# A change to a kernel

A Trainium2 kernel in raw Bass for eight cores. Each change is traced through the code before it is run; then its result is given, and at the end why.

## The inputs

From the reference program:

~~~python
kernel_name = 'mk_adaln_d1_jaxref_2048_d9c8e3'
def setup_inputs(seed: int = 0):
    np.random.seed(seed)
    _w = jnp.asarray
    def _L0_attn_setup():
        import math
        import jax, jax.numpy as jnp
        import numpy as np
        HID = 2048
        H = 16
        HKV = 8
        D = HID // H
        F = D
        SEQ = 2048
        BATCH = 2
        THETA = 10000.0
        def _rotate_half(x):
            x1, x2 = (x[..., :x.shape[-1] // 2], x[..., x.shape[-1] // 2:])
            return jnp.concatenate((-x2, x1), axis=-1)
        def _softmax_kernel(x, R):
            n = jnp.sqrt(jnp.sum(x * x, axis=-1, keepdims=True))
            x = x / jnp.maximum(n, 1e-06)
            p = jnp.einsum('...d,ed->...e', x, R)
            feats = jnp.concatenate([jnp.sin(p), jnp.cos(p)], axis=-1)
            return feats / math.sqrt(F)
        key = jax.random.key(seed)
        ks = jax.random.split(key, 10)
        s = lambda k, shape, scale=0.02: jax.random.normal(k, shape, dtype=jnp.float32) * scale
        return {'hidden_states': jax.random.normal(ks[0], (BATCH, SEQ, HID), dtype=jnp.float32), 'Wq': s(ks[1], (HID, HID)), 'bq': s(ks[2], (HID,)), 'Wk': s(ks[3], (HKV * D, HID)), 'bk': s(ks[4], (HKV * D,)), 'Wv': s(ks[5], (HKV * D, HID)), 'bv': s(ks[6], (HKV * D,)), 'Wo': s(ks[7], (HID, HID)), 'bo': s(ks[8], (HID,)), 'rand_matrix': jax.random.normal(ks[9], (F // 2, D), dtype=jnp.float32)}
    _L0_attn_in = _L0_attn_setup()
    def _L0_ffn_setup():
        import jax, jax.numpy as jnp
        import numpy as np
        DIM = 2048
        HID = 1024
        E = 8
        K = 2
        SHID = HID * 1
        INIT = 0.02
        key = jax.random.key(seed)
        ks = jax.random.split(key, 9)
        return {'x': jax.random.normal(ks[0], (2, 1024, DIM), jnp.float32), 'expert_bias': jnp.zeros((E,), jnp.float32), 'gate_w': jax.random.normal(ks[1], (E, DIM), jnp.float32) * INIT, 'w1': jax.random.normal(ks[2], (E, HID, DIM), jnp.float32) * INIT, 'w2': jax.random.normal(ks[3], (E, DIM, HID), jnp.float32) * INIT, 'w3': jax.random.normal(ks[4], (E, HID, DIM), jnp.float32) * INIT, 'sw1': jax.random.normal(ks[5], (SHID, DIM), jnp.float32) * INIT, 'sw2': jax.random.normal(ks[6], (DIM, SHID), jnp.float32) * INIT, 'sw3': jax.random.normal(ks[7], (SHID, DIM), jnp.float32) * INIT}
    _L0_ffn_in = _L0_ffn_setup()
    _L0_c = _w((lambda *s: np.random.randn(*s).astype(np.float32) * 0.05)(4, 2048))
    _L0_wmod = _w((lambda *s: np.random.randn(*s).astype(np.float32) * 0.05)(2048, 6 * 2048) * (2048 ** -0.5))
    _d = {
        "L0_attn_hidden_states": _L0_attn_in["hidden_states"],
        "L0_attn_Wq": _L0_attn_in["Wq"],
        "L0_attn_bq": _L0_attn_in["bq"],
        "L0_attn_Wk": _L0_attn_in["Wk"],
        "L0_attn_bk": _L0_attn_in["bk"],
        "L0_attn_Wv": _L0_attn_in["Wv"],
        "L0_attn_bv": _L0_attn_in["bv"],
        "L0_attn_Wo": _L0_attn_in["Wo"],
        "L0_attn_bo": _L0_attn_in["bo"],
        "L0_attn_rand_matrix": _L0_attn_in["rand_matrix"],
        "L0_ffn_expert_bias": _L0_ffn_in["expert_bias"],
        "L0_ffn_gate_w": _L0_ffn_in["gate_w"],
        "L0_ffn_w1": _L0_ffn_in["w1"],
        "L0_ffn_w2": _L0_ffn_in["w2"],
        "L0_ffn_w3": _L0_ffn_in["w3"],
        "L0_ffn_sw1": _L0_ffn_in["sw1"],
        "L0_ffn_sw2": _L0_ffn_in["sw2"],
        "L0_ffn_sw3": _L0_ffn_in["sw3"],
        "L0_c": _L0_c,
        "L0_wmod": _L0_wmod,
    }
    _x0 = _d["L0_attn_hidden_states"]
    _d["L0_attn_hidden_states"] = jax.random.normal(jax.random.fold_in(jax.random.key(seed), 1), (4, 2048, 2048), dtype=_x0.dtype)
    del _x0
    return _d
~~~

## The kernel

This version passes the check below. Parts that the changes do not touch are left out, as marked.

~~~python
import contextlib
import numpy as np
import concourse.bass as bass
import concourse.mybir as mybir
from concourse.bass_utils import run_bass_kernel_spmd
F32 = mybir.dt.float32
BF16 = mybir.dt.bfloat16
I32 = mybir.dt.int32
U32 = mybir.dt.uint32
AF = mybir.ActivationFunctionType
ALU = mybir.AluOpType
AX = mybir.AxisListType
# ... lines 13 to 16 left out
S = 2048
# ... lines 18 to 28 left out
def _prep(inputs):
# ... lines 30 to 59 left out
    shared["ebias"] = f32(inputs["L0_ffn_expert_bias"]).reshape(1, 8)
    shared["rt"] = R.T.copy()
    shared["bqc"] = np.ascontiguousarray(f32(inputs["L0_attn_bq"]).reshape(16, 128).T)
    shared["bkc"] = np.ascontiguousarray(f32(inputs["L0_attn_bk"]).reshape(8, 128).T)
    shared["bv"] = f32(inputs["L0_attn_bv"]).reshape(1, 1024)
    shared["bo"] = f32(inputs["L0_attn_bo"]).reshape(1, 2048)
    shared["ident"] = np.eye(128, dtype=np.float32)
# ... lines 67 to 73 left out
    num = np.zeros((128, 80), np.float32)
    num[:, 0:8] = 8.0 - np.arange(8)
    num[:, 8:16] = 128.0 * np.arange(8)
    num[:, 16:38] = 128.0 * np.arange(1, 23)
    num[:, 38:61] = np.arange(23)
    num[:, 61:77] = np.arange(16) % 8
    num[:, 77] = np.arange(128)
    shared["num"] = num
# ... lines 82 to 93 left out
    for core in range(8):
# ... lines 95 to 99 left out
        m["crowp"] = np.ascontiguousarray(c[b].reshape(NIC, 128).T)
# ... lines 101 to 104 left out
NB = 23
GROUPS = [(0, 12), (12, 23)]
WAVES = [(0, 4), (4, 8), (8, 12), (16, 20), (20, 23), (12, 16)]
SETS = [(0, 4), (4, 8), (8, 12), (12, 16), (16, 20), (20, 23)]
NDN = 14
NY = 8
NO = 4
SET_OPS = [0, 1, 2, 3, 4, 6, 8]
BLOCKS = [("wkt", 0), ("wkt", 1), ("wqt", 0), ("wqt", 1),
# ... lines 114 to 126 stand in the diff
NORM_STEP = {78: 0, 80: 1, 82: 2, 84: 3, 86: 4, 89: 5, 92: 6, 96: 7}
LAST = 100
def qk_unit(s):
    if 0 <= s < 32:
        return s
    if 48 <= s < 64:
        return s - 16
    return None
# ... lines 135 to 140 left out
def row_ops(i):
    return sum(4 if MODS[k] // 4 in (2, 5) else 1 for k in range(8, i))
def col_ops(i):
    return sum(3 if MODS[k] // 4 == 1 else 2 for k in range(i))
# ... lines 145 to 160 left out
def _build():
    nc = bass.Bass("TRN2", target_bir_lowering=False)
    dram = {}
    for name, shape in [
        ("xin", [TOWN, D]), ("xown", [TOWN, D]), ("crowp", [128, 16]),
        ("wqt", [4, 128, NIC, 512]), ("bqc", [128, 16]),
        ("wkt", [2, 128, NIC, 512]), ("bkc", [128, 8]),
        ("wvt", [2, 128, NIC, 512]), ("bv", [1, 1024]),
        ("wot", [4, 128, NIC, 512]), ("bo", [1, 2048]),
        ("wmod", [24, 128, NIC, 512]), ("rt", [128, 64]),
        ("wup", [8, NIC, 128, E, 256]), ("wdn", [4, 8, 128, E, 512]),
        ("tri", [128, 128]), ("num", [128, 80]), ("iota", [128, 128]),
        ("sw1i", [8, 128, NIC, 128]), ("sw3i", [8, 128, NIC, 128]),
        ("sw2i", [8, 128, D]),
        ("gwt", [128, 128]), ("ebias", [1, 8]),
        ("cost", [128, TOWN]), ("sint", [128, TOWN]),
        ("ident", [128, 128]), ("amask", [128, 128]), ("hot", [128, 7]), ("pick", [36, 4]),
    ]:
        dram[name] = nc.dram_tensor(name, shape, F32, kind="ExternalInput").ap()
# ... lines 180 to 186 left out
    with contextlib.ExitStack() as st:
        def sbuf(name, shape, dt):
            return st.enter_context(nc.sbuf_tensor(name, shape, dt))
        def sem(name):
            return st.enter_context(nc.semaphore(name))
# ... lines 192 to 197 left out
        R2 = at("R2", 128, [128, 16384], BF16)
# ... lines 199 to 204 left out
        identf = sbuf("identf", [128, 128], F32)
# ... lines 206 to 213 left out
        numb = sbuf("numb", [128, 80], F32)
# ... lines 215 to 217 left out
        invhl = sbuf("invhl", [128, 2048], BF16)
        hp = sbuf("hp", [128, 12], BF16)
        hot, pick = hp[:, 0:7], hp[0:36, 8:12]
        scolf = sbuf("scolf", [128, 16], F32)
        scol = sbuf("scol", [128, 16], BF16)
        cacol = sbuf("cacol", [128, 16], F32)
        sacol = sbuf("sacol", [128, 16], F32)
        bqc = sbuf("bqcol", [128, 16], F32)
        bkc = sbuf("bkcol", [128, 8], F32)
        bst = sbuf("bst", [128, 24], F32)
        lnc = sbuf("lnc", [128, 64], F32)
        few = sbuf("few", [128, 28], F32)
        gm, ebc, phase = few[:, 0:16], few[:, 16:24], few[:, 24:27]
        pb0 = st.enter_context(nc.psum_tensor("pb0", [128, 2048], F32))
# ... lines 232 to 243 stand in the diff
        col_v = sem("col_v")
        row_v = sem("row_v")
        mod_st = sem("mod_st")
        ln_v = sem("ln_v")
        ln_sqrt = sem("ln_sqrt")
        ln_norm = sem("ln_norm")
        ln_tr = sem("ln_tr")
        xt_a = sem("xt_a")
        xt_v = sem("xt_v")
        aff_a = sem("aff_a")
        aff_v = sem("aff_v")
        u_mm = sem("u_mm")
        u_ev = sem("u_ev")
        u_q = sem("u_q")
        n2_mm = sem("n2_mm")
# ... lines 259 to 326 left out
        rsf = RS[:]
        rsb = RS[:].bitcast(BF16)
        r34f = R34[:]
        r3b = R34[:, 0:8192].bitcast(BF16)
        r4f = R34[:, 8192:16384]
        r4b = R34[:, 8192:16384].bitcast(BF16)
        awb = AW[:]
        hT = R2[:]
# ... lines 335 to 340 stand in the diff
        vtok = r3b[:, 0:8192]
        outT = r3b
        gac = r4f[:, 0:2048]
        qc = [r4b[:, 4096 + i * 512:4096 + (i + 1) * 512] for i in range(7)]
        qs = [r4b[:, 7680 + i * 512:7680 + (i + 1) * 512] for i in range(7)]
        wturn = r4f[:, 5632:6144]
        qb = [r4b[:, 12288:12800], r4b[:, 12800:13312]]
        sq = [r4b[:, 13312:13824], r4b[:, 13824:14336]]
        turn = [r4f[:, 7168:7680], r4f[:, 7680:8192]]
        n2s = invhl[0:4, 1024:2048].bitcast(F32)
# ... lines 351 to 361 stand in the diff
        r2f = R2[:, 8192:16384].bitcast(F32)
        x1s = [rsf[:, 0:2048], rsf[:, 2048:4096], r2f[:, 0:2048], r2f[:, 2048:4096]]
        cb1 = rsf[:, 12288:14336]
        sb = rsf[:, 14336:16384]
        h2tok = invhl[:]
        h2T = rsb[:, 8192:24576]
        gsc, bi, eq, cand, o1, o2 = (modr[:, 64 * i:64 * (i + 1)] for i in range(6))
        selb = modr[:, 384:416].bitcast(BF16)
        rev8, c128, c128m, c23, tile16, lane = (
            numb[:, i:j] for i, j in
# ... lines 372 to 381 left out
        oneh, vals = trig[:], invhl[:, 0:16 * 5 * NB]
        slot3 = slots[:].rearrange("p (b c) -> p b c", c=2)
        hs = R2[:, 0:8192]
        xr = [r2f[:, 0:2048], r2f[:, 2048:4096]]
        sw2 = r3b
# ... lines 387 to 391 left out
        hb = ([R2[:, b * 1024:(b + 1) * 1024] for b in range(16)]
              + [awb[:, 14336:15360], awb[:, 15360:16384]]
              + [trig[:, 0:1024], trig[:, 1024:2048], invhl[:, 0:1024], invhl[:, 1024:2048]]
              + [modr[:].bitcast(BF16)])
        silu = [identf[:], ot[:].bitcast(F32)]
        htile = ([rowsA[:, 128 * i:128 * (i + 1)] for i in range(8)]
                 + [small[:, 128 * i:128 * (i + 1)] for i in range(4)])
        awf = AW[:].bitcast(F32)
        yt = [rsf[:, 12288 + 512 * i:12800 + 512 * i] for i in range(NY)]
        ya, yb, xq = ([awf[:, 1536 * i + 512 * j:1536 * i + 512 * (j + 1)] for i in range(NO)]
                      for j in range(3))
        gs = [awf[:, 6144:6656], awf[:, 6656:7168]]
        def slot(i):
            return awb[:, i * 2048:(i + 1) * 2048]
# ... lines 406 to 416 stand in the diff
                return kfeat.rearrange("p (g h j) -> p g h j", g=64, h=8)[
                    :, 32 * half:32 * half + 32, head, :]
# ... lines 419 to 437 stand in the diff
                    jb = MODS[i]
                    s.wait_ge(row_v, row_ops(i + 1))
                    s.dma_start(dmod[jb // 4:jb // 4 + 1, (jb % 4) * 512:(jb % 4 + 1) * 512],
                                mrow).then_inc(mod_st, 16)
                    if i == 11:
                        s.wait_ge(mod_st, 64)
                        s.wait_ge(u_mm, 1)
                        s.dma_start(gac, dmod[2:3, :].broadcast_to([128, D])).then_inc(gac_ld, 16)
                if 40 <= p < 48:
                    t = p - 40
                    s.wait_ge(u_ev, p + 1)
# ... lines 449 to 457 left out
            s.wait_ge(u_mm, 48)
            s.dma_start(iota, dram["iota"]).then_inc(iota_ld, 16)
            for t in range(4):
                if t == 0:
                    s.wait_ge(a_mm, 16)
                if t == 2:
                    s.wait_ge(u_mm, STEPS)
                s.dma_start(x1s[t], dram["xown"][t * 128:(t + 1) * 128, :]).then_inc(x1_ld[t], 16)
            s.wait_ge(mod_st, 16 * 16)
            s.wait_ge(po_mm, 32)
            s.dma_start(cb1, dmod[4:5, :].broadcast_to([128, D])).then_inc(cbs_ld, 16)
            s.dma_start(sb, dmod[3:4, :].broadcast_to([128, D])).then_inc(cbs_ld, 16)
            for t in range(8):
# ... lines 471 to 474 left out
                if t < 4:
                    s.wait_ge(xn_a, 4 * (t + 1))
                    s.wait_ge(x1_st[t], 16)
                    s.dma_start(x1s[t], dram["xown"][(t + 4) * 128:(t + 5) * 128, :]
# ... lines 479 to 481 left out
            s.dma_start(gb, dmod[5:6, :].broadcast_to([128, D])).then_inc(gb_ld, 16)
# ... lines 483 to 495 left out
            for p in range(4):
# ... lines 497 to 500 left out
                s.dma_start(gs[p % 2], dmod[5:6, p * 512:(p + 1) * 512].broadcast_to([128, 512])
                            ).then_inc(gs_ld[p % 2], 16)
                for b in range(NB):
                    n = p * NB + b
                    s.wait_ge(y_v, n + 1)
                    s.dma_start(yd[p][b * 128:(b + 1) * 128, :], yt[n % NY]).then_inc(y_st[n % NY], 16)
            for i in range(NO):
                s.wait_ge(out_st[i], 16 * (32 // NO))
        def sync_xr(s, t):
            s.wait_ge(x1_st[t % 4], 16 * (t // 4 + 1))
# ... lines 511 to 519 stand in the diff
        def load_blk(g, c):
            name, b = BLOCKS[c]
            dst, done, _ = blk_at[c]
            g.dma_start(dst.rearrange("p (c n) -> p c n", c=NIC), dram[name][b]).then_inc(done, 16)
        def load_wo(g, ob):
            g.dma_start(wo_blk[ob].rearrange("p (c n) -> p c n", c=NIC),
                        dram["wot"][ob]).then_inc(ld_wo[ob], 16)
        def pool_x1(g, w):
            t, ob = wo_tile(w)
            if ob == 0:
                g.wait_ge(x1_ld[t % 4], 16 * (t // 4 + 1))
            g.wait_ge(wo_v, w + 1)
            xsl = x1s[t % 4][:, ob * 512:(ob + 1) * 512]
            g.tensor_tensor(xsl, xsl, evt[w % 2], ALU.add).then_inc(x_add, 1)
        def pool_h2(g, t):
            if t:
                g.wait_ge(t2_mm, 2 * t)
                g.wait_ge(h2_st, 16 * t)
            else:
                g.wait_ge(iv_mm, 48)
            for k in range(4):
                cs = slice(512 * k, 512 * (k + 1))
# ... lines 542 to 547 stand in the diff
            g.dma_start(amaskb, dram["amask"]).then_inc(const_pool, 16)
            g.dma_start(trig[:, 0:1024], dram["cost"]).then_inc(const_pool, 16)
            g.dma_start(trig[:, 1024:2048], dram["sint"]).then_inc(const_pool, 16)
            g.dma_start(hot, dram["hot"]).then_inc(const_pool, 16)
            g.dma_start(pick, dram["pick"]).then_inc(const_pool, 16)
# ... lines 553 to 593 stand in the diff
            load_wo(g, 2)
            for p in range(STEPS, LAST):
                w = p - STEPS
                if w == 7:
                    g.wait_ge(f_sin, 48)
                    load_wo(g, 3)
                if w < 32:
                    pool_x1(g, w)
# ... lines 602 to 604 left out
        def load_sw(g, qi):
            par = qi % 2
            for w, (ld, up, src) in enumerate(((w1_ld, up1, "sw1i"), (w3_ld, up3, "sw3i"))):
# ... lines 608 to 610 left out
                g.dma_start(awb[:, c0:c0 + 4096].rearrange("p (c q n) -> p c q n", c=2, q=NIC),
                            dram[src][2 * qi:2 * qi + 2].rearrange("c p q n -> p c q n")
                            ).then_inc(ld[par], 16)
        def load_up(g, hc, k):
# ... lines 615 to 619 left out
            g.dma_start(ring[k][:].rearrange("p (e n) -> p e n", e=E), dram["wup"][hc, k]
                        ).then_inc(up_ld[k], 16)
        def load_dn(g, p, k):
# ... lines 623 to 625 left out
            g.dma_start(w2r[n % NDN][:].rearrange("p (e n) -> p e n", e=E), dram["wdn"][p, k]
# ... lines 627 to 646 left out
        def pool_moe(g):
# ... lines 648 to 650 left out
            g.dma_start(sw2.rearrange("p (c n) -> p c n", c=8),
                        dram["sw2i"].rearrange("c p n -> p c n")).then_inc(sw2_ld, 16)
# ... lines 653 to 688 left out
        def pe_ln(t, n):
            t.wait_ge(ln_norm, n + 1)
            for q in range(4):
                k = 4 * n + q
                if k >= 4:
                    t.wait_ge(xt_v if k % 2 else xt_a, (k - 4) // 2 + 1)
                for c in range(4):
                    ic = 4 * q + c
                    ins = t.transpose(P[2 + k % 4][:, c * 128:(c + 1) * 128],
                                      rsf[:, n * 2048 + ic * 128:n * 2048 + (ic + 1) * 128], identf[:])
                ins.then_inc(ln_tr, 1)
        def pe_mod_col(t, i):
            half, nth = mod_at(i)
            t.wait_ge(ld_s[half], 16 * nth)
            if i >= 2:
                t.wait_ge(col_v, col_ops(i - 1))
            for kc in range(NIC):
                ins = t.matmul(P[i % 2], scol[:, kc:kc + 1].broadcast_to([128, 128]),
                               slot_s[half][:, kc * 512:(kc + 1) * 512],
                               start=(kc == 0), stop=(kc == NIC - 1))
            ins.then_inc(mod_mm, 1)
        def pe_mod_row(t, i):
            half, nth = mod_at(i)
            t.wait_ge(ld_s[half], 16 * nth)
            t.wait_ge(row_v, row_ops(i))
            for kc in range(NIC):
                ins = t.matmul(P[7][0:1, :], scol[:, kc:kc + 1],
                               slot_s[half][:, kc * 512:(kc + 1) * 512],
                               start=(kc == 0), stop=(kc == NIC - 1))
            ins.then_inc(mod_mm, 1)
# ... lines 719 to 744 left out
            now = SCORES.get(p, [])
            if 1 <= pos <= len(now) - 1:
                pe_av(t, now[pos - 1])
            if pos < len(now):
                pe_score(t, now[pos])
        def pe_proj(t, p):
            c, u = divmod(p, 8)
            w, ld, nth = blk_at[c]
# ... lines 753 to 760 stand in the diff
            for ic in range(NIC):
                if is_v:
                    lhs = hT[:, ic * 1024 + u * 128:ic * 1024 + u * 128 + 128]
                    rhs = w[:, ic * 512:ic * 512 + 512]
# ... lines 765 to 770 stand in the diff
            if is_v:
                ins = t.matmul(P[p % 2], onesr[0:1], rowsA[0:1, (c - 4) * 512:(c - 3) * 512],
                               start=False, stop=True)
            ins.then_inc(u_mm, 1)
# ... lines 775 to 781 stand in the diff
                     start=(u == 0), stop=(u == 3)).then_inc(n2_mm, 1)
        def pe_inv(t, n):
            u, b = n % 4, n // 4
            t.wait_ge(b_v, 4 * b + 4)
            t.wait_ge(iv_ev, n)
            t.matmul(P[4], pick[:, u:u + 1].broadcast_to([36, 128]), inv[b % 2],
                     start=True, stop=True).then_inc(iv_mm, 1)
# ... lines 789 to 802 stand in the diff
                t.wait_ge(u_ev, STEPS)
            elif w == 2:
                t.wait_ge(row_v, row_ops(24))
            else:
                t.wait_ge(wo_v, w - 2)
            if w == 16:
                t.wait_ge(o_ev, 32)
            bank = P[(0, 1, 7)[w % 3]]
            for j in range(NIC):
                t.matmul(bank, outT[:, j * 1024 + tile * 128:j * 1024 + tile * 128 + 128],
# ... lines 813 to 818 stand in the diff
        def pe_ln2(t, n):
            t.wait_ge(h2_p, 4 * n + 4)
            if n:
                t.wait_ge(t2_ev, 2 * n)
            else:
                t.wait_ge(f_v, 3 * 48)
            for half in range(2):
                bank = P[3 + half].bitcast(BF16)
                for c in range(8):
                    ic = 8 * half + c
                    ins = t.transpose(bank[:, c * 128:(c + 1) * 128],
                                      h2tok[:, ic * 128:(ic + 1) * 128], identb[:])
                ins.then_inc(t2_mm, 1)
        def pe_gate(t, n):
# ... lines 833 to 835 left out
            for ic in range(NIC):
                ins = t.matmul(P[2][:, n * 8:(n + 1) * 8],
                               h2T[:, ic * 1024 + n * 128:ic * 1024 + n * 128 + 128],
                               gwtb[:, ic * 8:(ic + 1) * 8], start=(ic == 0), stop=(ic == NIC - 1))
            ins.then_inc(gate_mm, 1)
        def pe_up(t, ld, s, nth, pu, done):
            t.wait_ge(ld, 16 * nth)
            for ic in range(NIC):
                for th in range(2):
                    ins = t.matmul(pu[:, th * 512:(th + 1) * 512],
                                   slot(s)[:, ic * 128:(ic + 1) * 128],
                                   h2T[:, ic * 1024 + th * 512:ic * 1024 + (th + 1) * 512],
                                   start=(ic == 0), stop=(ic == NIC - 1))
            ins.then_inc(done, 1)
        def pe_hg(t, order, n):
# ... lines 851 to 853 left out
            for half in range(2):
# ... lines 855 to 858 left out
                for c in range(8):
                    ic = 8 * half + c
                    ins = t.transpose(bank[:, c * 128:(c + 1) * 128],
                                      hg[b][:, ic * 128:(ic + 1) * 128], identb[:])
                ins.then_inc(hg_mm, 1)
        def pe_set(t, n):
# ... lines 865 to 867 left out
            if n >= 2:
                m, r = divmod(n - 2, 6)
                t.wait_ge(hb_ev, m * SET_OPS[6] + SET_OPS[r + 1])
            else:
                t.wait_ge(hg_ev, 2 * NB)
            bank = P[6 + n % 2].bitcast(BF16)
            for b in range(b0, b1):
                ins = t.transpose(bank[:, (b - b0) * 128:(b - b0 + 1) * 128],
# ... lines 876 to 888 stand in the diff
            for p in range(LAST):
                if qk_unit(p - 6) is not None:
                    pe_inv(t, qk_unit(p - 6))
                if p < STEPS:
                    pe_proj(t, p)
                elif p < STEPS + 32:
                    pe_wo(t, p - STEPS)
                if qk_unit(p - 1) is not None:
                    pe_norm2(t, qk_unit(p - 1))
                if qk_unit(p - 6) is not None:
                    pe_feat(t, qk_unit(p - 6))
                if p in MOD_STEP:
                    pe_mod_row(t, MOD_STEP[p])
# ... lines 902 to 932 left out
            for q in range(32):
                tile, ob = divmod(q, 4)
                if q >= 4:
                    t.wait_ge(sd_g, q - 3)
                for hc in range(8):
                    ins = t.matmul(P[q % 4], hs[:, hc * 1024 + tile * 128:hc * 1024 + tile * 128 + 128],
                                   sw2[:, hc * 2048 + ob * 512:hc * 2048 + ob * 512 + 512],
# ... lines 940 to 950 left out
            for hc in range(8):
                off = pe_offsets(t, regs, hc, 1792)
                for g, (b0, b1) in enumerate(GROUPS):
                    for k in range(NIC):
# ... lines 955 to 958 left out
                        for b in range(b0, b1):
# ... lines 960 to 970 left out
                            elif g == 1 and b == NB - 1:
# ... lines 972 to 1025 left out
        def act_affine(s, q):
            s.wait_ge(col_v, col_ops(5 + q))
# ... lines 1028 to 1030 left out
            for ic in (4 * q, 4 * q + 1):
                s.activation(hT[:, ic * 1024:(ic + 1) * 1024], r34f[:, ic * 1024:(ic + 1) * 1024],
                             AF.Identity, bias=sacol[:, ic:ic + 1],
                             scale=cacol[:, ic:ic + 1]).then_inc(aff_a, 1)
# ... lines 1035 to 1039 left out
            s.copy(outT.rearrange("p (j h g) -> p j h g", j=16, h=16)[
                       :, :, 8 * half:8 * half + 8, 4 * i:4 * i + 4],
                   P[6].rearrange("p (g h j) -> p j h g", g=4, h=8)).then_inc(o_ev, 1)
        def act_proj(s, p):
            c, u = divmod(p, 8)
            s.wait_ge(u_mm, p + 1)
            if c in (4, 5):
                s.copy(vtok[:, u * 1024 + (c - 4) * 512:u * 1024 + (c - 3) * 512],
                       P[p % 2]).then_inc(u_ev, 1)
# ... lines 1049 to 1057 stand in the diff
            s.activation(n2s, P[2][0:4, :], AF.Sqrt).then_inc(n2_rt, 1)
        def act_inv(s, n):
            s.wait_ge(iv_mm, n + 1)
            s.wait_ge(f_v, 3 * n)
            s.copy(wturn, P[4]).then_inc(iv_ev, 1)
        def act_sin(s, n):
            s.wait_ge(f_v, 3 * n + 3)
            s.activation(feat_of(n), turn[n % 2].rearrange("p (g j) -> p g j", g=32), AF.Sin, bias=phase[:, 1:2],
# ... lines 1066 to 1072 left out
                    s.wait_ge(h2_p, 4 * n + k - 1)
                s.activation(y1[k % 2], x1s[n % 4][:, 512 * k:512 * (k + 1)], AF.Identity,
                             bias=lnc[:, c + 4:c + 5], scale=lnc[:, c + 3:c + 4]).then_inc(xn_a, 1)
        def act_t2(s, n):
            for half in range(2):
                s.wait_ge(t2_mm, 2 * n + half + 1)
                s.copy(h2T.rearrange("p (c t) -> p c t", c=NIC)[:, 8 * half:8 * half + 8,
                                                                n * 128:(n + 1) * 128],
# ... lines 1081 to 1087 stand in the diff
                act_norm(s, n)
                act_xt(s, n - 1)
            act_xt(s, 7)
            for q in range(4):
                act_affine(s, q)
            s.wait_ge(const_v, 12)
            for p in range(LAST):
                if p - 1 in SCORES:
# ... lines 1096 to 1099 left out
                if qk_unit(p - 6) is not None:
                    act_inv(s, qk_unit(p - 6))
# ... lines 1102 to 1105 left out
                n = qk_unit(p - 1)
                if n is not None and n % 4 == 3:
                    act_root(s, n // 4)
                if qk_unit(p - 7) is not None:
                    act_sin(s, qk_unit(p - 7))
# ... lines 1111 to 1166 left out
        def act_set(s, n):
# ... lines 1168 to 1175 left out
            if r < 4:
                s.copy(R2[:, b0 * 1024:b1 * 1024].rearrange("p (b c) -> p b c", b=4)[:, :, cs],
                       bank[:, 0:512].rearrange("p (b c) -> p b c", b=4)).then_inc(hb_ev, 1)
            elif r == 4:
# ... lines 1180 to 1183 left out
            else:
                s.copy(invhl[:].rearrange("p (b c) -> p b c", b=2)[:, :, cs],
# ... lines 1186 to 1202 left out
        def dve_ln(v, n):
            v.wait_ge(x_ld[n], 16)
            dve_stats(v, n, rsf[:, n * 2048:(n + 1) * 2048], 8 * n)
            dve_shift(v, n)
        def dve_xt(v, n):
            for q in (1, 3):
                k = 4 * n + q
                v.wait_ge(ln_tr, k + 1)
                v.tensor_copy(xt_dst(n, q),
                              P[2 + k % 4].rearrange("p (c t) -> p c t", c=4)).then_inc(xt_v, 1)
        def dve_col(v, i):
            jb = MODS[i]
            dst = (cacol if jb // 4 == 1 else sacol)[:, (jb % 4) * 4:(jb % 4) * 4 + 4]
            t3 = ctmp.rearrange("p (c k) -> p c k", c=4)
            first = col_ops(i)
            v.wait_ge(mod_mm, i + 1)
            v.tensor_mul(t3, P[i % 2].rearrange("p (c k) -> p c k", c=4),
                         identf[:].unsqueeze(1).broadcast_to([128, 4, 128])).then_inc(col_v, 1)
            v.wait_ge(col_v, first + 1)
            v.reduce_sum(dst, t3, axis=AX.X).then_inc(col_v, 1)
            if jb // 4 == 1:
                v.wait_ge(col_v, first + 2)
                v.tensor_scalar_add(dst, dst, 1.0).then_inc(col_v, 1)
        def dve_affine(v, q):
            v.wait_ge(col_v, col_ops(5 + q))
# ... lines 1228 to 1230 left out
            for ic in (4 * q + 2, 4 * q + 3):
                v.tensor_scalar(hT[:, ic * 1024:(ic + 1) * 1024], r34f[:, ic * 1024:(ic + 1) * 1024],
                                cacol[:, ic:ic + 1], sacol[:, ic:ic + 1],
                                ALU.mult, ALU.add).then_inc(aff_v, 1)
        def dve_row(v, i):
            kind = MODS[i] // 4
            first = row_ops(i)
            g = P[7][0:1, :]
            v.wait_ge(mod_mm, i + 1)
# ... lines 1240 to 1242 left out
            elif kind == 3:
                v.tensor_copy(mrow, g).then_inc(row_v, 1)
            else:
                v.tensor_scalar(sgn, g, 0.0, -0.5, ALU.is_ge, ALU.add).then_inc(row_v, 1)
                v.tensor_scalar(mrow, g, -1.0, 0.25, ALU.mult, ALU.max).then_inc(row_v, 1)
                v.wait_ge(row_v, first + 2)
                v.tensor_tensor(mrow, g, mrow, ALU.max).then_inc(row_v, 1)
                v.wait_ge(row_v, first + 3)
                v.scalar_tensor_tensor(mrow, mrow, 2.0, sgn, ALU.mult, ALU.mult).then_inc(row_v, 1)
        def dve_unit(v, p, n):
            ts = slice((n % 2) * 512, (n % 2) * 512 + 512)
            v.wait_ge(u_ev, p + 1)
            if n >= 7:
# ... lines 1256 to 1264 stand in the diff
            v.tensor_scalar_max(n2s, n2s, 1e-6).then_inc(b_v, 1)
            v.wait_ge(b_v, 4 * b + 1)
            v.reciprocal(n2s, n2s).then_inc(b_v, 1)
            v.wait_ge(b_v, 4 * b + 2)
            if b >= 2:
                v.wait_ge(iv_mm, 4 * (b - 1))
            v.tensor_copy(hi, n2s).then_inc(b_v, 1)
            v.wait_ge(b_v, 4 * b + 3)
            v.tensor_sub(lo, n2s, hi).then_inc(b_v, 1)
        def dve_feat(v, n):
            v.wait_ge(iv_ev, n + 1)
            v.wait_ge(p_mm, n + 1)
            v.tensor_mul(wturn, P[3], wturn).then_inc(f_v, 1)
            v.wait_ge(f_v, 3 * n + 1)
            if n >= 2:
                v.wait_ge(f_sin, n - 1)
            v.tensor_scalar(turn[n % 2], wturn, phase[:, 0:1], ROUND, ALU.add, ALU.add
                            ).then_inc(f_v, 1)
            v.wait_ge(f_v, 3 * n + 2)
            v.scalar_tensor_tensor(turn[n % 2], turn[n % 2], ROUND, wturn,
                                   ALU.subtract, ALU.subtract).then_inc(f_v, 1)
        def dve_mask(v, a):
# ... lines 1287 to 1291 left out
            v.tensor_mul(a16[a % 2].rearrange("p (g c) -> p g c", g=4),
                         P[5].rearrange("p (g c) -> p g c", g=4),
                         amaskb.unsqueeze(1).broadcast_to([128, 4, 128])).then_inc(a_v, 1)
        def dve_wo(v, w):
            tile, ob = wo_tile(w)
# ... lines 1297 to 1299 left out
            elif w == 1:
                v.wait_ge(n2_mm, 48)
            else:
                v.wait_ge(x_add, w - 1)
            v.tensor_mul(evt[w % 2], P[(0, 1, 7)[w % 3]],
                         gac[:, ob * 512:(ob + 1) * 512]).then_inc(wo_v, 1)
# ... lines 1306 to 1315 left out
        def dve_route(v):
            r3 = lambda a: a.rearrange("p (t e) -> p t e", t=8)
            r16 = lambda a: a.rearrange("p (i b) -> p i b", i=16)
            lane23 = lambda a: a.unsqueeze(2).broadcast_to([128, 16, NB])
            best, rev = gm[:, 0:8], gm[:, 8:16]
            last = lambda a, n: a.unsqueeze(2).broadcast_to([128, 8, n])
            v.wait_ge(gate_sg, 1)
            v.tensor_tensor(r3(bi), r3(gsc), ebc.unsqueeze(1).broadcast_to([128, 8, 8]),
                            ALU.add).then_inc(rt_v, 1)
            for c, o in enumerate((o1, o2)):
# ... lines 1326 to 1331 left out
                v.tensor_tensor(r3(cand), r3(eq), rev8.unsqueeze(1).broadcast_to([128, 8, 8]),
# ... lines 1333 to 1355 left out
            v.tensor_tensor(r3(cmpA), last(car[:, 64:72], 8),
                            c128.unsqueeze(1).broadcast_to([128, 8, 8]), ALU.is_gt).then_inc(rt_v, 1)
# ... lines 1358 to 1364 left out
            v.scalar_tensor_tensor(r3(basep), start[:, 0:8].unsqueeze(1).broadcast_to([128, 8, 8]),
# ... lines 1366 to 1375 left out
            v.tensor_tensor(cmpB.rearrange("p (i m) -> p i m", i=16),
                            pAB.unsqueeze(2).broadcast_to([128, 16, 22]),
                            c128m.unsqueeze(1).broadcast_to([128, 16, 22]), ALU.is_ge).then_inc(rt_v, 1)
# ... lines 1379 to 1383 left out
            v.tensor_tensor(r16(inblk), c23.unsqueeze(1).broadcast_to([128, 16, NB]),
# ... lines 1385 to 1390 left out
            v.tensor_tensor(oneh.rearrange("p (i s) -> p i s", i=16),
                            iota.unsqueeze(1).broadcast_to([128, 16, 128]),
                            within.unsqueeze(2).broadcast_to([128, 16, 128]), ALU.is_equal
# ... lines 1394 to 1406 left out
            v.tensor_tensor(e3, c23[0:1].unsqueeze(2).broadcast_to([1, NB, 8]),
                            start[0:1, 1:9].unsqueeze(1).broadcast_to([1, NB, 8]),
# ... lines 1409 to 1415 left out
            v.wait_ge(rt_mm, 2)
            v.wait_ge(rt_v, 58)
            v.tensor_copy(tabS, P[6][:, 128:128 + 5 * NB]).then_inc(slot_v, 1)
            v.wait_ge(slot_v, 1)
            part = lambda q: tabS[:, q * NB:(q + 1) * NB]
            v.scalar_tensor_tensor(slot3[:, :, 0], part(1), 128.0, part(0), ALU.mult, ALU.add
                                   ).then_inc(slot_v, 1)
            v.tensor_add(part(2), part(2), part(3)).then_inc(tab_v, 1)
# ... lines 1424 to 1430 stand in the diff
                v.tensor_scalar_mul(rs[0:64, c:c + 64], rtf[1][0:64], INV2PI).then_inc(const_v, 1)
                v.tensor_scalar_mul(rs[64:128, c:c + 64], rtf[1][64:128], -INV2PI
                                    ).then_inc(const_v, 1)
            v.memset(onesr, 1.0).then_inc(const_v, 1)
            v.memset(invhl[:], 0.0).then_inc(const_v, 1)
            v.memset(phase[0:64, 0:2], 0.0).then_inc(const_v, 1)
# ... lines 1437 to 1453 stand in the diff
            v.wait_ge(const_pool, 16 * 9)
            v.wait_ge(const_v, 12)
            for p in range(LAST):
                if p - 1 in SCORES and len(SCORES[p - 1]) > 2:
                    dve_mask(v, SCORES[p - 1][2])
                for a in SCORES.get(p, [])[:2]:
# ... lines 1460 to 1470 stand in the diff
                    dve_wo(v, p - STEPS)
                if p in NORM_STEP:
                    dve_ln2(v, NORM_STEP[p])
            dve_route(v)
            for hc in range(8):
                v.wait_ge(mo_s, hc + 1)
                v.wait_ge(up3, hc + 1)
                v.tensor_mul(hs[:, hc * 1024:(hc + 1) * 1024], scr,
                             pb1[:, (hc % 2) * 1024:(hc % 2) * 1024 + 1024]).then_inc(mo_h, 1)
            v.wait_ge(gb_ld, 16)
            for q in range(32):
                tile, ob = divmod(q, 4)
                if ob == 0:
                    v.wait_ge(xr_ld[tile % 2], 16 * (tile // 2 + 1))
                v.wait_ge(sd_mm, q + 1)
                v.tensor_mul(sdt[q % 2], P[q % 4], gb[:, ob * 512:(ob + 1) * 512]).then_inc(sd_g, 1)
                v.wait_ge(sd_g, q + 1)
                xsl = xr[tile % 2][:, ob * 512:(ob + 1) * 512]
# ... lines 1489 to 1525 left out
def kernel(**inputs):
    in_maps = _prep(inputs)
    nc = _build()
    res = run_bass_kernel_spmd(nc, in_maps, core_ids=list(range(8)))
# ... lines 1530 to 1535 left out
~~~

## The check

Each version is built for the chip and then run in the instruction-level simulator with its race detector on. The run must end, and the outputs must be finite and agree with the reference within bounds. A version can fail by a data race, a semaphore race, a deadlock, NaN or inf, wrong values, a read of memory that it has not written, or a refusal by the build. The simulator fills memory that was never written with NaN and refuses most reads of bytes that still belong to an earlier tile.

## Change 1, to the kernel above

~~~diff
--- before.py
+++ after.py
@@ -114,13 +114,7 @@
           ("wvt", 0), ("wvt", 1), ("wqt", 2), ("wqt", 3)]
 STEPS = 64
 MODS = [4, 5, 6, 7, 0, 1, 2, 3] + list(range(8, 24))
-MOD_STEP = {}
-for _i in range(8):
-    MOD_STEP[8 * (_i // 2) + (2, 5)[_i % 2]] = 8 + _i
-for _i in range(6):
-    MOD_STEP[32 + 8 * (_i // 3) + (1, 4, 6)[_i % 3]] = 16 + _i
-MOD_STEP[50] = 22
-MOD_STEP[53] = 23
+MOD_STEP = {1 + 3 * _i: 8 + _i for _i in range(16)}
 SCORES = {}
 for _a in range(32):
     SCORES.setdefault((56 if _a < 16 else 71) + (_a % 16) // 3, []).append(_a)
@@ -232,12 +226,15 @@
         pb1 = st.enter_context(nc.psum_tensor("pb1", [128, 2048], F32))
         P = [(pb0 if i < 4 else pb1)[:, (i % 4) * 512:(i % 4) * 512 + 512] for i in range(8)]
         const_sp = sem("const_sp")
+        scol_ld = sem("scol_ld")
+        ident_ld = sem("ident_ld")
+        sq_a = sem("sq_a")
         const_pool = sem("const_pool")
         const_v = sem("const_v")
         scol_done = sem("scol_done")
         ld_s = [sem("ld_s0"), sem("ld_s1")]
-        ld_q = {2: sem("ld_q2"), 3: sem("ld_q3"), 5: sem("ld_q5")}
-        ld_wo = [ld_s[0], ld_s[1], sem("ld_wo2"), sem("ld_wo3")]
+        ld_q = {2: sem("ld_q2"), 3: sem("ld_q3"), 5: sem("ld_q5"), 6: sem("ld_q6")}
+        ld_wo = [ld_s[1], ld_s[0], sem("ld_wo2"), sem("ld_wo3")]
         bo_ld = sem("bo_ld")
         x_ld = [sem("x_ld%d" % i) for i in range(8)]
         mod_mm = sem("mod_mm")
@@ -335,6 +332,7 @@
         ctmp = R2[:, 15360:16384].bitcast(F32)
         slot_s = [awb[:, 0:8192], awb[:, 8192:16384]]
         slot_q = {i: rsb[:, j * 8192:(j + 1) * 8192] for i, j in ((2, 0), (3, 1), (5, 3))}
+        slot_q[6] = r3b[:, 8192:16384]
         qfeat = rsb[:, 0:16384]
         kfeat = rsb[:, 16384:24576]
         v16 = rsb[:, 24576:32768]
@@ -351,11 +349,11 @@
         inv = [invhl[0:36, 0:512], invhl[0:36, 512:1024]]
         a16 = [modr[:, 0:256].bitcast(BF16), modr[:, 256:512].bitcast(BF16)]
         mrow = modr[0:1, :]
-        sgn = r3b[0:1, 8192:8704]
+        sgn = invhl[64:65, 0:512]
         rtf = [modr[:, 0:64], modr[:, 64:128]]
         cosT = trig[:, 0:1024]
         sinT = trig[:, 1024:2048]
-        wo_blk = [slot_s[0], slot_s[1], R2[:, 0:8192], r4b[:, 4096:12288]]
+        wo_blk = [slot_s[1], slot_s[0], R2[:, 0:8192], r4b[:, 4096:12288]]
         bo_row = trig[0:1, :]
         evt = [r4f[:, 6144:6656], r4f[:, 6656:7168]]
         y1 = turn
@@ -406,11 +404,9 @@
         blk_at = [(slot_q[2], ld_q[2], 1), (slot_q[3], ld_q[3], 1),
                   (slot_q[2], ld_q[2], 2), (slot_q[3], ld_q[3], 2),
                   (slot_q[5], ld_q[5], 1), (slot_q[3], ld_q[3], 3),
-                  (slot_s[0], ld_s[0], 12), (slot_s[1], ld_s[1], 14)]
+                  (slot_q[6], ld_q[6], 1), (slot_s[0], ld_s[0], 13)]
         def mod_at(i):
-            if i < 22:
-                return i % 2, i // 2 + 1
-            return 1, i - 10
+            return i % 2, i // 2 + 1
         def feat_of(n):
             head, half = (n if n < 16 else n - 16) // 2, n % 2
             if n < 16:
@@ -419,19 +415,19 @@
             return qfeat[:, head * 1024 + half * 512:head * 1024 + half * 512 + 512].rearrange(
                 "p (g j) -> p g j", g=32)
         def sync_prog(s):
-            s.dma_start(scolf[:], dram["crowp"]).then_inc(const_sp, 16)
+            s.dma_start(scolf[:], dram["crowp"]).then_inc(scol_ld, 16)
             for t in range(8):
                 s.dma_start(rsf[:, t * 2048:(t + 1) * 2048],
                             dram["xin"][t * 128:(t + 1) * 128, :]).then_inc(x_ld[t], 16)
                 if t == 0:
-                    s.dma_start(identf[:], dram["ident"]).then_inc(const_sp, 16)
-                    s.dma_start(rtf[0], dram["rt"]).then_inc(const_sp, 16)
-                    s.dma_start(rtf[1][0:64], dram["rt"][64:128, :]).then_inc(const_sp, 16)
-                    s.dma_start(rtf[1][64:128], dram["rt"][0:64, :]).then_inc(const_sp, 16)
-                    s.dma_start(numb[:], dram["num"]).then_inc(const_sp, 16)
-                    s.dma_start(bqc[:], dram["bqc"]).then_inc(const_sp, 16)
-                    s.dma_start(bkc[:], dram["bkc"]).then_inc(const_sp, 16)
-                    s.dma_start(ebc, dram["ebias"].broadcast_to([128, 8])).then_inc(const_sp, 16)
+                    s.dma_start(identf[:], dram["ident"]).then_inc(ident_ld, 16)
+            s.dma_start(rtf[0], dram["rt"]).then_inc(const_sp, 16)
+            s.dma_start(rtf[1][0:64], dram["rt"][64:128, :]).then_inc(const_sp, 16)
+            s.dma_start(rtf[1][64:128], dram["rt"][0:64, :]).then_inc(const_sp, 16)
+            s.dma_start(numb[:], dram["num"]).then_inc(const_sp, 16)
+            s.dma_start(bqc[:], dram["bqc"]).then_inc(const_sp, 16)
+            s.dma_start(bkc[:], dram["bkc"]).then_inc(const_sp, 16)
+            s.dma_start(ebc, dram["ebias"].broadcast_to([128, 8])).then_inc(const_sp, 16)
             for p in range(STEPS):
                 if p in MOD_STEP:
                     i = MOD_STEP[p]
@@ -511,9 +507,7 @@
             s.dma_start(xr[t % 2], x1d[t * 128:(t + 1) * 128, :]).then_inc(xr_ld[t % 2], 16)
         def load_mod(g, i):
             half, _ = mod_at(i)
-            if i >= 22:
-                g.wait_ge(mod_mm, i)
-            elif i >= 2:
+            if i >= 2:
                 g.wait_ge(mod_mm, i - 1)
             g.dma_start(slot_s[half].rearrange("p (c n) -> p c n", c=NIC),
                         dram["wmod"][MODS[i]]).then_inc(ld_s[half], 16)
@@ -542,6 +536,7 @@
                 g.wait_ge(y1_v, 4 * t + k + 1)
                 g.tensor_tensor(h2tok[:, cs], y1[k % 2], sb[:, cs], ALU.add).then_inc(h2_p, 1)
         def gpsimd_prog(g):
+            g.wait_ge(x_ld[1], 16)
             load_mod(g, 0)
             load_mod(g, 1)
             g.dma_start(identb[:], dram["ident"]).then_inc(const_pool, 16)
@@ -553,41 +548,40 @@
             g.dma_start(gwtb, dram["gwt"]).then_inc(const_pool, 16)
             g.dma_start(trib, dram["tri"]).then_inc(const_pool, 16)
             g.dma_start(rowsA[0:1, :], dram["bv"]).then_inc(const_pool, 16)
-            for i in range(2, 7):
+            for i in range(2, 8):
                 load_mod(g, i)
             g.wait_ge(ln_tr, 8)
             load_blk(g, 0)
-            for i in (7, 8, 9):
-                load_mod(g, i)
+            load_mod(g, 8)
             g.wait_ge(ln_tr, 16)
             load_blk(g, 1)
-            for i in (10, 11):
+            for i in (9, 10, 11):
                 load_mod(g, i)
             g.wait_ge(u_mm, 8)
             load_blk(g, 2)
-            for i in (12, 13):
+            load_mod(g, 12)
+            g.wait_ge(aff_a, 8)
+            g.wait_ge(aff_v, 8)
+            load_blk(g, 6)
+            for i in (13, 14):
                 load_mod(g, i)
             g.wait_ge(u_mm, 16)
             load_blk(g, 3)
-            for i in (14, 15):
+            for i in (15, 16):
                 load_mod(g, i)
             g.wait_ge(ln_tr, 32)
             load_blk(g, 4)
-            for i in (16, 17, 18):
+            for i in (17, 18, 19):
                 load_mod(g, i)
             g.wait_ge(u_mm, 32)
             load_blk(g, 5)
-            for i in (19, 20, 21):
+            for i in (20, 21, 22, 23):
                 load_mod(g, i)
-            g.wait_ge(mod_mm, 21)
-            load_blk(g, 6)
-            for i in (22, 23):
-                load_mod(g, i)
+            g.wait_ge(mod_mm, 23)
+            load_blk(g, 7)
             g.wait_ge(mod_mm, 24)
-            load_blk(g, 7)
-            g.wait_ge(u_mm, 56)
             load_wo(g, 0)
-            g.wait_ge(u_q, 3 * 48)
+            g.wait_ge(u_q, 2 * 48)
             g.dma_start(bo_row, dram["bo"]).then_inc(bo_ld, 16)
             g.wait_ge(u_mm, STEPS)
             load_wo(g, 1)
@@ -753,8 +747,7 @@
             if u == 0:
                 t.wait_ge(ld, 16 * nth)
             if p == 0:
-                t.wait_ge(aff_a, 8)
-                t.wait_ge(aff_v, 8)
+                t.wait_ge(col_v, col_ops(7))
             if p >= 2:
                 t.wait_ge(u_ev, p - 1)
             is_v = c in (4, 5)
@@ -765,6 +758,9 @@
                 else:
                     lhs = w[:, ic * 512 + (u // 2) * 128:ic * 512 + (u // 2) * 128 + 128]
                     rhs = hT[:, ic * 1024 + (u % 2) * 512:ic * 1024 + (u % 2) * 512 + 512]
+                if p == 0 and ic % 4 == 0:
+                    t.wait_ge(aff_a, ic // 2 + 2)
+                    t.wait_ge(aff_v, ic // 2 + 2)
                 ins = t.matmul(P[p % 2], lhs, rhs, start=(ic == 0), stop=(not is_v and ic == NIC - 1))
                 if ic in (4, 9):
                     pe_pending(t, p, ic // 5)
@@ -775,7 +771,7 @@
             pe_pending(t, p, 2)
         def pe_norm2(t, n):
             u, b = n % 4, n // 4
-            t.wait_ge(u_q, 3 * n + 3)
+            t.wait_ge(sq_a, n + 1)
             if u == 0 and b:
                 t.wait_ge(n2_rt, b)
             t.matmul(P[2][0:4, :], hot[:, 3 - u:7 - u], sq[n % 2],
@@ -789,14 +785,14 @@
         def pe_feat(t, n):
             if n:
                 t.wait_ge(f_v, 3 * n - 2)
+            t.wait_ge(u_q, 2 * n + 2)
             t.matmul(P[3], rc, qc[n % 7], start=True, stop=False)
             t.matmul(P[3], rs, qs[n % 7], start=False, stop=True).then_inc(p_mm, 1)
         def pe_wo(t, w):
             tile, ob = wo_tile(w)
             if w < 16 and tile == 0:
-                t.wait_ge(ld_wo[ob], 16 * (13, 15, 1, 1)[ob])
+                t.wait_ge(ld_wo[ob], 16 * (13, 14, 1, 1)[ob])
             if w == 0:
-                t.wait_ge(bo_ld, 16)
                 t.wait_ge(o_ev, 16)
                 t.wait_ge(u_ev, STEPS - 1)
             elif w == 1:
@@ -813,6 +809,8 @@
                          wo_blk[ob][:, j * 512:(j + 1) * 512], start=(j == 0), stop=False)
                 if j in (4, 9):
                     pe_pending(t, STEPS + w, j // 5)
+            if w == 0:
+                t.wait_ge(bo_ld, 16)
             t.matmul(bank, onesr[0:1], bo_row[:, ob * 512:(ob + 1) * 512],
                      start=False, stop=True).then_inc(wo_mm, 1)
             pe_pending(t, STEPS + w, 2)
@@ -876,13 +874,14 @@
                                   htile[b % 12], identb[:])
             ins.then_inc(t_mm, 1)
         def tensor_prog(t):
-            t.wait_ge(const_sp, 16 * 9)
+            t.wait_ge(ident_ld, 16)
             t.wait_ge(scol_done, 1)
-            for i in range(4):
-                pe_ln(t, 2 * i)
-                pe_ln(t, 2 * i + 1)
-                pe_mod_col(t, i)
-            for i in range(4, 8):
+            for i in range(5):
+                pe_ln(t, i)
+            pe_mod_col(t, 0)
+            for i in range(5, 8):
+                pe_ln(t, i)
+            for i in range(1, 8):
                 pe_mod_col(t, i)
             t.wait_ge(const_pool, 16 * 9)
             t.wait_ge(const_v, 12)
@@ -1049,9 +1048,13 @@
                 return
             n = qk_unit(p)
             if n >= 2:
-                s.wait_ge(u_q, 3 * n - 3)
+                s.wait_ge(u_q, 2 * n - 2)
             col = bkc[:, n // 2:n // 2 + 1] if n < 16 else bqc[:, n // 2 - 8:n // 2 - 7]
             s.activation(qb[n % 2], P[p % 2], AF.Identity, bias=col).then_inc(u_ev, 1)
+            s.wait_ge(u_ev, p + 1)
+            if n >= 2:
+                s.wait_ge(n2_mm, n - 1)
+            s.activation(sq[n % 2], qb[n % 2], AF.Square).then_inc(sq_a, 1)
         def act_root(s, b):
             s.wait_ge(n2_mm, 4 * b + 4)
             s.wait_ge(b_v, 4 * b)
@@ -1081,7 +1084,7 @@
                        P[3 + half].bitcast(BF16).rearrange("p (c t) -> p c t", c=8)
                        ).then_inc(t2_ev, 1)
         def scalar_prog(s):
-            s.wait_ge(const_sp, 16 * 9)
+            s.wait_ge(scol_ld, 16)
             s.activation(scol[:], scolf[:], AF.Silu).then_inc(scol_done, 1)
             act_norm(s, 0)
             for n in range(1, 8):
@@ -1256,9 +1259,6 @@
                 v.wait_ge(p_mm, n - 6)
             v.tensor_mul(qc[n % 7], qb[n % 2], cosT[:, ts]).then_inc(u_q, 1)
             v.tensor_mul(qs[n % 7], qb[n % 2], sinT[:, ts]).then_inc(u_q, 1)
-            if n >= 2:
-                v.wait_ge(n2_mm, n - 1)
-            v.tensor_mul(sq[n % 2], qb[n % 2], qb[n % 2]).then_inc(u_q, 1)
         def dve_inverse(v, b):
             hi, lo = inv[b % 2][0:4], inv[b % 2][32:36]
             v.wait_ge(n2_rt, b + 1)
@@ -1424,7 +1424,15 @@
             v.wait_ge(tab_v, 1)
             v.tensor_add(slot3[:, :, 1].bitcast(F32), part(2), part(4)).then_inc(slot_v, 1)
         def vector_prog(v):
-            v.wait_ge(const_sp, 16 * 9)
+            dve_ln(v, 0)
+            for i in range(1, 8):
+                if i == 6:
+                    v.wait_ge(ident_ld, 16)
+                    dve_col(v, 0)
+                dve_ln(v, i)
+                dve_xt(v, i - 1)
+            dve_xt(v, 7)
+            v.wait_ge(const_sp, 16 * 7)
             v.tensor_scalar_mul(rc[:, 0:64], rtf[0], INV2PI).then_inc(const_v, 1)
             v.tensor_scalar_mul(rc[:, 64:128], rtf[0], INV2PI).then_inc(const_v, 1)
             for c in (0, 64):
@@ -1437,17 +1445,8 @@
             v.memset(phase[64:128, 0:1], 0.25).then_inc(const_v, 1)
             v.memset(phase[64:128, 1:2], 1.5707963).then_inc(const_v, 1)
             v.memset(phase[:, 2:3], -TURN).then_inc(const_v, 1)
-            dve_ln(v, 0)
-            dve_ln(v, 1)
-            dve_xt(v, 0)
-            for i in range(3):
-                dve_ln(v, 2 * i + 2)
-                dve_xt(v, 2 * i + 1)
+            for i in range(1, 4):
                 dve_col(v, i)
-                dve_ln(v, 2 * i + 3)
-                dve_xt(v, 2 * i + 2)
-            dve_xt(v, 7)
-            dve_col(v, 3)
             for i in range(4, 8):
                 dve_col(v, i)
                 dve_affine(v, i - 4)
@@ -1460,11 +1459,11 @@
                     dve_mask(v, a)
                 if p < STEPS and qk_unit(p) is not None:
                     dve_unit(v, p, qk_unit(p))
+                if qk_unit(p - 6) is not None:
+                    dve_feat(v, qk_unit(p - 6))
                 n = qk_unit(p - 1)
                 if n is not None and n % 4 == 3:
                     dve_inverse(v, n // 4)
-                if qk_unit(p - 6) is not None:
-                    dve_feat(v, qk_unit(p - 6))
                 if p in MOD_STEP:
                     dve_row(v, MOD_STEP[p])
                 if STEPS <= p < STEPS + 32:
~~~

### Trace

1. The hunks in order.
   - `MOD_STEP` becomes steps 1, 4, ..., 46 for mods 8 to 23.
   - New semaphores `scol_ld`, `ident_ld`, `sq_a`, `ld_q[6]`; `ld_wo` swaps its halves.
   - `slot_q[6] = r3b[:, 8192:16384]`.
   - `sgn` moves from `r3b[0:1, 8192:8704]` to `invhl[64:65, 0:512]`; `wo_blk` swaps 0 and 1.
   - `blk_at` entries 6 and 7, `mod_at` plain parity.
   - Sync: constants issued after the x loads, `const_sp` now has fewer increments.
   - `load_mod`, the Pool load order, the `u_q` totals (2 per unit).
   - PE: `pe_proj` waits at p = 0, `pe_norm2` on `sq_a`, `pe_feat` on `u_q`, `pe_wo` counts and `bo_ld`, LN/mod_col order.
   - ACT: `AF.Square` into `sq`, start on `scol_ld`.
   - DVE: `sq` multiply removed, LN first, `dve_feat` before `dve_inverse`.

2. `const_sp`: the increments left are rt, rt, rt, num, bqc, bkc, ebias, seven in all, and DVE waits `16 * 7`. ACT and PE wait `const_v` 12, which DVE raises only after that wait, so `bqc` and `bkc` are covered. `identf` is read by PE after `ident_ld` 16 and by DVE's `dve_col(v, 0)` after its own wait. `scolf` has `scol_ld`. All have a writer before the first printed read.

3. Could the start-up deadlock? PE runs LN 0 to 4, then mod column 0. `pe_ln(4)` needs `xt` up to tile 3. DVE before `dve_col(v, 0)` at i = 6 has done `dve_ln` 0 to 5 and `dve_xt` 0 to 4, so PE reaches column 0. `pe_ln` 5 to 7 then proceed. `pe_mod_col(2)` needs `col_ops(1)`, from `dve_col(0)`; column 3 needs `dve_col(1)`, issued after `dve_xt(7)`. The Pool loads up to mod 7 need `mod_mm` 6, with no Pool wait on a later step between. No cycle.

4. `pe_proj` at p = 0 uses P[0], last written by mod column 6. The wait `col_ops(7)` covers `dve_col(6)`'s reading of it. P[1] (mod 7) is reused at p = 1, and p = 0 has by then waited `aff_a` 8 (ic = 12: 12//2+2), which needs `col_ops(8)`. At ic = 0 the wait is 2 on each engine, i.e. chunks 0 to 3; ic = 4 gives 4. The counts match two chunks per engine per q.

5. Slots: mods 0..23 by parity give 12 loads per half. `load_blk(7)` waits `mod_mm` 23, so mod 22 in half 0 has been consumed; it is load 13 of `ld_s[0]`, as `blk_at` says. `load_wo(0)` waits 24 and is load 13 of `ld_s[1]`; `load_wo(1)` after `u_mm` 64 is load 14 of `ld_s[0]`. `(13, 14, 1, 1)` agrees. Mod 23 runs at step 46, and block 7 is needed at step 56. Last trips: `load_mod(23)` waits `mod_mm` 22, from mod 21 at step 40. No loop.

6. `load_blk(6)` writes r3b columns 8192 on, fp32 columns 4096 to 8191 of R34. These held the transposed x, read by the affines; the Pool waits `aff_a` 8 and `aff_v` 8. PE reads the block at steps 48 to 55, before the score products of step 56 that feed `outT`. `vtok` is the lower half, disjoint.

7. `sq`: ACT writes after `u_ev` p+1 and, for n >= 2, `n2_mm` n-1, which is the PE read of the same buffer two units back. `pe_norm2` waits `sq_a` n+1. `qb[n % 2]` is rewritten after `u_q` 2n-2, i.e. both products of unit n-2; the Square of n-2 precedes the Identity of unit n-1 on ACT, and ACT waits for that Identity's `u_ev` before it goes on to unit n. `pe_feat` waits `u_q` 2n+2 for its `qc`, `qs`. `bo_row` over trig waits `u_q` 96, the 48th unit. Sound.

8. DVE order: `dve_feat` for n = p-6 needs `pe_inv(n)`, which needs `b_v` 4b+4. For b = 0 the inverse is issued at step 4, the first feat at step 6; for unit 4, steps 8 and 10. Placing feat ahead of inverse within one step makes no cycle.

9. Now `sgn`. Its bytes: `invhl` partition 64, columns 0 to 511, bf16. `inv` covers partitions 0 to 35 and `n2s` 0 to 3, so nothing else lives there during steps 1 to 46, and `h2tok` comes later. Bytes are free and only DVE touches them, ordered by `row_v` first+2 and first+3.

10. Are the operands legal? For kinds 2 and 5, `dve_row` ends in `v.scalar_tensor_tensor(mrow, mrow, 2.0, sgn, ALU.mult, ALU.mult)`. `mrow = modr[0:1, :]` is SBUF starting at partition 0. `sgn` is now SBUF starting at partition 64. So two SBUF tensor inputs start in quadrants 0 and 2. The Trainium skill, on VectorE ("Two Vector instructions with no wait between them"), says the compiler back end compares the start partitions of the SBUF inputs of `scalar_tensor_tensor`, among others, and refuses the instruction with NCC_IBIR297 where they differ. Before the change both started at partition 0.

11. Is that line reached? MODS[8..11] = 8..11 have kind 2, and MODS[20..23] kind 5. `row_ops` counts four increments for those kinds, and the printed `else` branch holds four. Eight such instructions are emitted. Elsewhere the mixed quadrants are only in outputs: `tensor_sub(lo, n2s, hi)` reads partitions 0 and 0 and writes 32, which that check does not compare. The first writing of `sgn` reads PSUM partition 0 and writes partition 64, a single input, so not caught.

12. Weighing. Waits and counts traced above close; lines 1240 to 1242 and the bodies of `pe_pending` are not visible. The illegal operand pair is static and independent of schedule, so it is met at the build, before any run. The remaining doubt is whether this build applies that refusal; if it does not, the rest looks consistent and the version would probably pass. The forecast is a refusal by the build over `mrow` and `sgn`.

Verdict before the run: the build refuses it (chance of passing: 14 in 100).

### Result

The version failed with a data race.

~~~text
RaceCondition: Serialization hazard (Vector (DVE) instruction with SBUF inputs in different quadrants then Vector (DVE) read through the second SBUF read interface): the earlier instruction is DVE instruction #128 and engine DVE is only synchronized with DVE instructions through #127 when the current instruction issues; the earlier instruction's two SBUF tensor inputs start in different quadrants (groups of 32 partitions), the current one has two SBUF tensor inputs or may run in a two-port perf mode (trn2: and reads a quadrant of the earlier one's second input), and the engine does not wait until it is empty before any instruction after the earlier one, the current one included: it can hang.
Earlier instruction:
I-20739 : DVE TensorScalarPtr out=[dt.float32@modr_set:[[512, 1], [1, 512]]] in=[dt.float32@modr_set:[[512, 1], [1, 512]], 2, dt.bfloat16@invhl_set+131072:[[2048, 1], [1, 512]]] op0=AluOpType.mult reverse0=False op1=AluOpType.mult reverse1=False apply_transpose=False is_tensor_scalar_addr=False is_scalar_tensor_tensor=True is_tensor_tensor_scan=False negate_second_output=False  update:S[row_v]++1
Current instruction:
I-20741 : DVE TensorTensor out=[dt.bfloat16@R34_44_set+21504:[[32768, 128], [1, 512]]] in=[dt.bfloat16@R34_44_set+28672:[[32768, 128], [1, 512]], dt.bfloat16@trig_set:[[2048, 128], [1, 512]]] op=AluOpType.mult  update:S[u_q]++1
~~~

## Trying a fix

Step 10 found the operand pair, though it foresaw a build refusal. DVE instruction #128, I-20739, reads `mrow` on partition 0 and `sgn` on partition 64; I-20741, the `qs` product, follows unheld. Both inputs need one quadrant. `mrow` can join `sgn`; `sgn`'s old bytes now hold block 6.

~~~diff
--- before.py
+++ after.py
@@ -349,5 +349,5 @@
         inv = [invhl[0:36, 0:512], invhl[0:36, 512:1024]]
         a16 = [modr[:, 0:256].bitcast(BF16), modr[:, 256:512].bitcast(BF16)]
-        mrow = modr[0:1, :]
+        mrow = modr[64:65, :]
         sgn = invhl[64:65, 0:512]
         rtf = [modr[:, 0:64], modr[:, 64:128]]
~~~

Both SBUF inputs of the sign product now start in quadrant 2; the max reads one input from PSUM, so it forms no such pair. `rtf` and `a16` already cover partition 64 of `modr`, so their ordering carries over, and the row and its store keep shape and counts. The risks are a left-out line that assumes partition 0, and a later race hidden by this early stop. The traced waits close, so a pass is likelier. Chance of passing: 79 in 100.

The patched version passed the check.

The pass confirms that the pair is gone and that this check found no later fault; the patched version was not run on a chip. The patch cures the fault, adds no wait and gives up no part of the change. The try's "the `qs` product" is false: I-20741 is the `cosT` product into `qc[2]`. "Both inputs need one quadrant" is too strong for the hang alone, which a wait would also prevent. All eight sign products read the same `mrow` and `sgn`, so the one line mends them all.

## Why change 1 failed

The rule is the Trainium skill's, on two Vector instructions with no wait between them: after one whose two SBUF tensor inputs start in different quadrants, a later one that reads the second input's quadrant through the second SBUF read interface can hang with it, unless a wait on the first, an explicit DRAIN or a held instruction comes between, or the later one is itself held.

Before the change `mrow` and `sgn` both started at partition 0, so the sign product formed no such pair.

By the page the chip can hang too, though its compiler back end would refuse this instruction first.

The trace in hindsight. Step 10 found the exact pair, but took from the section only the refusal NCC_IBIR297. Step 12 rested the forecast on the check's build applying that refusal, though it named the doubt; the result shows that this version got past the build to the race detector.

Step 12 then said that without the refusal "the rest looks consistent and the version would probably pass". The hang clause of the same section speaks against that. The printed order shows it: `dve_row` for mod 8 at step 1 ends with an increment, step 2 has no mod, and `dve_unit` comes next with `v.wait_ge(u_ev, p + 1)` and a two-input `tensor_mul`. That wait is not on the row's last `row_v` increment, and nothing in between is held. The product's second input, `cosT`, spans all partitions and so reads quadrant 2.

Step 9 is true of the bytes of `sgn`, but its waits on `row_v` first+2 and first+3 order only the earlier instructions of the row before their readers; they order nothing after the row's last instruction.

The counts in steps 2 to 8 recompute correctly. The patched version keeps them and passes, and no second fault showed.

To carry over. When a scratch row moves to another start partition, compare quadrants with the other SBUF tensor input of each Vector instruction that reads it; if they differ, follow the DVE queue through the later two-input or two-port instructions that read the second input's quadrant, and look for a wait on the first, an explicit DRAIN, or a held instruction, before or at each.
